# Placement of the prologue-only activation buffers under the down-projection weights, and the pacing of FP4 dequantisation steps in the prologue

A Trainium2 kernel in raw Bass, reviewed for correctness before it was run.

## The reference

~~~python
import numpy as np
import jax
import jax.numpy as jnp
def _softmax(x, axis=-1):
    return jax.nn.softmax(x, axis=axis)
def _gelu(x):
    return jax.nn.gelu(x, approximate=True)
def _silu(x):
    return jax.nn.silu(x)
def _sigmoid(x):
    return jax.nn.sigmoid(x)
def _layernorm(x, axis=-1, eps=1e-05):
    m = jnp.mean(x, axis=axis, keepdims=True)
    v = jnp.var(x, axis=axis, keepdims=True)
    return (x - m) / jnp.sqrt(v + eps)
def _scatter_add(tgt, idx, src, axis=0):
    return tgt.at[idx].add(src)
def _segment_sum(src, seg, n):
    return jax.ops.segment_sum(src, seg, n)
kernel_name = 'mk_adaln_d1_jaxref_r4_ca555a'
def setup_inputs(seed: int=0):
    np.random.seed(seed)
    _w = jnp.asarray
    def _L0_attn_setup():
        import jax, jax.numpy as jnp
        import numpy as np
        B, T, D, R = (8, 512, 512, 4)
        key = jax.random.key(seed)
        ks = jax.random.split(key, 9)
        u = jax.random.normal(ks[0], (B, T, D), dtype=jnp.float32)
        a = 3.0 + 0.2 * jax.random.uniform(ks[1], (D,), dtype=jnp.float32)
        b = 0.02 * jax.random.normal(ks[2], (D,), dtype=jnp.float32)
        c = 0.02 * jax.random.normal(ks[3], (D,), dtype=jnp.float32)
        d = 0.02 * jax.random.normal(ks[4], (D,), dtype=jnp.float32)
        gate_w = jax.random.normal(ks[5], (D, D), dtype=jnp.float32) / np.float32(np.sqrt(D))
        gate_b = jnp.zeros((D,), dtype=jnp.float32)
        d_lr_u = 0.02 * jax.random.normal(ks[6], (D, R), dtype=jnp.float32)
        d_lr_v = 0.02 * jax.random.normal(ks[7], (R, D), dtype=jnp.float32)
        return {'u': u, 'a': a, 'b': b, 'c': c, 'd': d, 'gate_w': gate_w, 'gate_b': gate_b, 'd_lr_u': d_lr_u, 'd_lr_v': d_lr_v}
    _L0_attn_in = _L0_attn_setup()
    def _L0_ffn_setup():
        import jax, jax.numpy as jnp
        import numpy as np
        _FP4_LUT = jnp.array([0.0, 0.5, 1.0, 1.5, 2.0, 3.0, 4.0, 6.0, -0.0, -0.5, -1.0, -1.5, -2.0, -3.0, -4.0, -6.0], dtype=jnp.float32)
        GROUP_SIZE = 128
        EPS = 1e-06
        def _dequant_fp4(packed_i32, scales_f16, group_size):
            out_f, in_p = packed_i32.shape
            w = packed_i32.astype(jnp.uint32)
            shifts = jnp.arange(8, dtype=jnp.uint32) * 4
            nib = w[:, :, None] >> shifts & jnp.uint32(15)
            vals = _FP4_LUT[nib.astype(jnp.int32)].reshape(out_f, in_p * 8)
            s = scales_f16.astype(jnp.float32).T
            s_full = jnp.repeat(s, group_size, axis=1)
            return vals * s_full
        key = jax.random.key(seed)
        k1, k2, k3, k4, k5 = jax.random.split(key, 5)
        B, S, H, I = (4, 512, 512, 1408)
        x = jax.random.normal(k1, (B, S, H), dtype=jnp.float32)
        gate_up_packed = jax.random.randint(k2, (2 * I, H // 8), 0, 2147483647, dtype=jnp.int32)
        gate_up_scales = jax.random.uniform(k3, (H // GROUP_SIZE, 2 * I), dtype=jnp.float32).astype(jnp.float16)
        down_packed = jax.random.randint(k4, (H, I // 8), 0, 2147483647, dtype=jnp.int32)
        down_scales = jax.random.uniform(k5, (I // GROUP_SIZE, H), dtype=jnp.float32).astype(jnp.float16)
        return {'x': x, 'gate_up_packed': gate_up_packed, 'gate_up_scales': gate_up_scales, 'down_packed': down_packed, 'down_scales': down_scales}
    _L0_ffn_in = _L0_ffn_setup()
    _L0_c = _w((lambda *s: np.random.randn(*s).astype(np.float32) * 0.05)(4, 512))
    _L0_wmod = _w((lambda *s: np.random.randn(*s).astype(np.float32) * 0.05)(512, 6 * 512) * 512 ** (-0.5))
    _d = {'L0_attn_u': _L0_attn_in['u'], 'L0_attn_a': _L0_attn_in['a'], 'L0_attn_b': _L0_attn_in['b'], 'L0_attn_c': _L0_attn_in['c'], 'L0_attn_d': _L0_attn_in['d'], 'L0_attn_gate_w': _L0_attn_in['gate_w'], 'L0_attn_gate_b': _L0_attn_in['gate_b'], 'L0_attn_d_lr_u': _L0_attn_in['d_lr_u'], 'L0_attn_d_lr_v': _L0_attn_in['d_lr_v'], 'L0_ffn_gate_up_packed': _L0_ffn_in['gate_up_packed'], 'L0_ffn_gate_up_scales': _L0_ffn_in['gate_up_scales'], 'L0_ffn_down_packed': _L0_ffn_in['down_packed'], 'L0_ffn_down_scales': _L0_ffn_in['down_scales'], 'L0_c': _L0_c, 'L0_wmod': _L0_wmod}
    _x0 = _d['L0_attn_u']
    _d['L0_attn_u'] = jax.random.normal(jax.random.fold_in(jax.random.key(seed), 1), (4, 2048, 512), dtype=_x0.dtype)
    del _x0
    return _d
def reference(L0_attn_u, L0_attn_a, L0_attn_b, L0_attn_c, L0_attn_d, L0_attn_gate_w, L0_attn_gate_b, L0_attn_d_lr_u, L0_attn_d_lr_v, L0_ffn_gate_up_packed, L0_ffn_gate_up_scales, L0_ffn_down_packed, L0_ffn_down_scales, L0_c, L0_wmod):
    def _L0_attn_ref(u, a, b, c, d, gate_w, gate_b, d_lr_u, d_lr_v):
        import jax, jax.numpy as jnp
        import numpy as np
        B, T, D, R = (8, 512, 512, 4)
        Bs, Ts, Ds = u.shape
        rank = d_lr_u.shape[1]
        g = jax.nn.sigmoid(jnp.einsum('btd,ed->bte', u, gate_w) + gate_b)
        u_g = u * g
        aa = jnp.tanh(a)
        u_mean = jnp.mean(u_g, axis=1, keepdims=True)
        d_lr = u_mean @ d_lr_u @ d_lr_v / max(1.0, float(rank))
        d_eff = d + d_lr
        G = jnp.cumprod(jnp.broadcast_to(aa, (Ts, Ds)), axis=0)
        bu = b * u_g
        G_safe = G.at[0].set(jnp.maximum(G[0], 1e-06))
        z = bu / G_safe
        s = G * jnp.cumsum(z, axis=1)
        y = c * s + d_eff * u_g
        return y
    def _L0_ffn_ref(x, gate_up_packed, gate_up_scales, down_packed, down_scales):
        import jax, jax.numpy as jnp
        import numpy as np
        _FP4_LUT = jnp.array([0.0, 0.5, 1.0, 1.5, 2.0, 3.0, 4.0, 6.0, -0.0, -0.5, -1.0, -1.5, -2.0, -3.0, -4.0, -6.0], dtype=jnp.float32)
        GROUP_SIZE = 128
        EPS = 1e-06
        def _dequant_fp4(packed_i32, scales_f16, group_size):
            out_f, in_p = packed_i32.shape
            w = packed_i32.astype(jnp.uint32)
            shifts = jnp.arange(8, dtype=jnp.uint32) * 4
            nib = w[:, :, None] >> shifts & jnp.uint32(15)
            vals = _FP4_LUT[nib.astype(jnp.int32)].reshape(out_f, in_p * 8)
            s = scales_f16.astype(jnp.float32).T
            s_full = jnp.repeat(s, group_size, axis=1)
            return vals * s_full
        I = gate_up_packed.shape[0] // 2
        w_gu = _dequant_fp4(gate_up_packed, gate_up_scales, GROUP_SIZE)
        w_down = _dequant_fp4(down_packed, down_scales, GROUP_SIZE)
        gate_up = jnp.einsum('bsh,oh->bso', x, w_gu)
        gate, up = (gate_up[..., :I], gate_up[..., I:])
        h = jax.nn.silu(gate) * up
        y = jnp.einsum('bsi,hi->bsh', h, w_down)
        rms = jnp.sqrt(jnp.mean(y * y, axis=-1, keepdims=True) + EPS)
        return y / rms
    x = L0_attn_u
    mod = (_silu(L0_c) @ L0_wmod).reshape(L0_c.shape[0], 6, 1, -1)
    sa, ca, ga, sb, cb, gb = (mod[:, 0], mod[:, 1], mod[:, 2], mod[:, 3], mod[:, 4], mod[:, 5])
    ga = (2 * (ga >= 0) - 1) * jnp.maximum(jnp.abs(ga), 0.25)
    gb = (2 * (gb >= 0) - 1) * jnp.maximum(jnp.abs(gb), 0.25)
    h = _layernorm(x, axis=-1) * (1 + ca) + sa
    x = x + ga * _L0_attn_ref(h, L0_attn_a, L0_attn_b, L0_attn_c, L0_attn_d, L0_attn_gate_w, L0_attn_gate_b, L0_attn_d_lr_u, L0_attn_d_lr_v)
    h = _layernorm(x, axis=-1) * (1 + cb) + sb
    x = x + gb * _L0_ffn_ref(h, L0_ffn_gate_up_packed, L0_ffn_gate_up_scales, L0_ffn_down_packed, L0_ffn_down_scales)
    return x
_drawn_inputs = setup_inputs
def setup_inputs(seed=0):
    import zlib
    import numpy as np
    out = dict(_drawn_inputs(seed))
    spreads = {'L0_attn_gate_b': (0.0, 2.0)}
    factors = {'L0_attn_a': 8.0,
     'L0_attn_b': 8.0,
     'L0_attn_c': 8.0,
     'L0_attn_d': 8.0,
     'L0_attn_gate_w': 8.0,
     'L0_attn_d_lr_u': 64.0,
     'L0_attn_d_lr_v': 64.0}
    for name, (base, spread) in spreads.items():
        noise = np.random.default_rng([zlib.crc32(name.encode()), seed]).standard_normal(out[name].shape)
        drawn = base * np.exp(spread * noise) if base else spread * noise
        out[name] = jnp.asarray(drawn.astype(out[name].dtype))
    for name, factor in factors.items():
        out[name] = (out[name] * factor).astype(out[name].dtype)
    return out
~~~

## The kernel before

This version passed the check below.

Parts that the change does not touch are left out, as marked.

~~~python
import numpy as np
import concourse.bass as bass
from concourse import mybir
from contextlib import ExitStack
F32 = mybir.dt.float32
F32R = mybir.dt.float32r
F16 = mybir.dt.float16
I32 = mybir.dt.int32
ALU = mybir.AluOpType
ACT = mybir.ActivationFunctionType
P = 128
def adaln_block_kernel(nc, u, a, b, c, d, gate_w, gate_b, d_lr_u, d_lr_v,
                       gu_packed, gu_scales, dn_packed, dn_scales, cond, wmod, out):
    NB, T, D = u.shape
    HID = gu_packed.shape[0] // 2
    RANK = d_lr_u.shape[1]
    NMOD = wmod.shape[1] // D
    TOK = 512
    NSUB = TOK // P
    TPB = T // TOK
    DC = D // P
    NCH = HID // P
    WPG = P // 8
    SHIFT_UP = 2.0 ** 14
    LN_EPS = 1e-5
    RMS_EPS = 1e-6
    SA, CA, GA, SB, CB, GB = range(6)
    xv = u.rearrange("b (j s p) d -> (b j) s p d", p=P, s=NSUB)
    ov = out.rearrange("b (j s p) d -> (b j) s p d", p=P, s=NSUB)
    ug_dram = nc.dram_tensor("ug_scratch", [NB * TPB, P, DC, TOK], F32).ap()
    xn_dram = nc.dram_tensor("xnew_scratch", [NB * TPB, NSUB, P, D], F32).ap()
    gb_dram = nc.dram_tensor("gb_scratch", [NB, D], F32).ap()
    with ExitStack() as ctx:
        def sb(name, shape, dt, scope=ctx):
            return scope.enter_context(nc.sbuf_tensor(name, shape, dt))
        def pb(name):
            return ctx.enter_context(nc.psum_tensor(name, [P, 512], F32))
        def sem(name):
            return ctx.enter_context(nc.semaphore(name))
        W1 = sb("gu_w1", [P, DC, 2 * HID], F32R)
        W2 = sb("gu_w2", [P, DC, 2 * HID], F32R)
        WG = sb("gate_wT", [P, DC, D], F32)
        chan = sb("chan", [P, DC, TOK], F32)
        xa = sb("xa", [P, 2, D], F32)
        xb = sb("xb", [P, 2, D], F32)
        two = sb("two", [P, 2, D], F32)
        ugo = sb("ugo", [P, 2, TOK], F32)
        ident = sb("ident", [P, P], F32)
        vec = sb("vec", [P, 5, DC], F32)
        modT = sb("modT", [P, NB, 5, DC], F32)
        modA = sb("modA", [P, 2, DC], F32)
        modP = sb("modP", [P, 2, DC], F32)
        coef = sb("coef", [P, 2, DC], F32)
        usum = sb("usum", [P, DC, TPB], F32)
        umean = sb("umean", [P, DC], F32)
        lru = sb("lru", [P, DC, RANK], F32)
        lrv = sb("lrv", [P, DC, RANK], F32)
        lrp = sb("lrp", [P, DC, RANK], F32)
        carry = sb("carry", [P, DC], F32)
        stat = sb("stat", [P, 4, 6], F32)
        mvA = sb("mvA", [P, 2, 2], F32)
        mvP = sb("mvP", [P, 2, 2], F32)
        rsA = sb("rsA", [P, 2, 2], F32)
        rsP = sb("rsP", [P, 2, 2], F32)
        ssq = sb("ssq", [P, NSUB], F32)
        rms = sb("rms", [P, NSUB, 2], F32)
        consts = sb("consts", [P, 3], F32)
        k_pow = consts[:, 0:1]
        k_eps = consts[:, 1:3]
        vecs = sb("vecs", [P, 5, DC], F32)
        aa = vecs[:, 0, :]
        f0 = vecs[:, 1, :]
        bc_ = vecs[:, 2, :]
        dlr = vecs[:, 3, :]
        deff = vecs[:, 4, :]
        cT = sb("cT", [P, DC, NB], F32)
        crow, csig = xb[0:NB, 0, :], xb[0:NB, 1, :]
        with ExitStack() as early:
            wm = sb("wm", [P, 2, DC, D], F32, early)
            mrow = sb("mrow", [NB, NMOD * D], F32, early)
            mtmp = sb("mtmp", [NB, D], F32, early)
            chan_b = sb("chan_b", [P, DC, TOK], F32, early)
            xa_b = sb("xa_b", [P, 2, D], F32, early)
            gwr = chan_b
        V1 = sb("dn_w1", [P, NCH, D], F32R)
        V2 = sb("dn_w2", [P, NCH, D], F32R)
        with ExitStack() as early:
            gpk = sb("gu_words", [P, 2 * NCH, D // 8], I32, early)
            dpk = sb("dn_words", [P, DC, HID // 8], I32, early)
            scl = sb("scales", [P, 2, 2 * HID], F16, early)
            raw = sb("raw", [P, 2, 512], F32, early)
            nib = sb("nib", [P, 2 * HID], I32, early)
            ident16 = sb("ident16", [P, P], F16, early)
        X1 = sb("ffn_x1", [P, DC, TOK], F32R)
        X2 = sb("ffn_x2", [P, DC, TOK], F32R)
        S = sb("silu_up", [P, 2, TOK], F32)
        H1 = sb("h1", [P, 2, TOK], F32R)
        H2 = sb("h2", [P, 2, TOK], F32R)
        ysc = sb("y_scaled", [P, 2, D], F32)
        gbB = sb("gb_rows", [P, D], F32)
        yo = [ugo[:, 0, :], ugo[:, 1, :], ysc[:, 0, :], ysc[:, 1, :]]
        fin = [xb[:, 0, :], xb[:, 1, :], two[:, 0, :], two[:, 1, :]]
        bank = [pb("bank0"), pb("bank1")]
        gps = pb("gate_ps")
        ups = pb("up_ps")
        yps = [pb(f"y_ps{s}") for s in range(NSUB)]
        dq_banks = [ups] + yps[0:2]
        xT_banks = yps[2:4]
        NDQ = len(dq_banks)
        modps = gps
        S_ = {n: sem(n) for n in """
            cond_in vec_in lr_in gw_in gpk_in dpk_in ident_ok const_ok
            csig_ok silu_ok cT_mm cT_ok mod_mm mod_row modt_mm modt_ok mod_fix gb_saved
            gw_mm gw_ok gw_dve vec_tanh vec_fix
            dq_mm dq_top dq_nib dq_raw dq_w1 dq_w2
            a_stat a_mv a_eps a_rstd a_norm xT_mm hT_ok modA_ok gate_mm gate_sig ug_done
            um_done lr_mm lr_prod lr_sum d_eff d_tmp coef_ok
            p_first p_scan carry_ok p_mul yT_ok yT_mm x_new p_stat p_mv p_eps p_rstd p_norm hT2_mm modP_ok x_next
            x1_ok x2_ok g_mm u_mm sig_ok gs_ok h_ok h1_ok h2_ok d_mm
            y_mm sq_ok rms_a rms_ok y_used out_ok gb_in
        """.split()}
        wm_in = [sem(f"wm_in{i}") for i in range(2)]
        scl_in = [sem(f"scl_in{i}") for i in range(2)]
        xa_in = [sem(f"xa_in{i}") for i in range(2)]
        xab_in = [sem(f"xab_in{i}") for i in range(2)]
        xb_in = [sem(f"xb_in{i}") for i in range(2)]
        fin_in = [sem(f"fin_in{i}") for i in range(NSUB)]
        ug_out = [sem(f"ug_out{i}") for i in range(2)]
        ug_in = sem("ug_in")
        xn_out = [sem(f"xn_out{i}") for i in range(2)]
        y_out = [sem(f"y_out{i}") for i in range(NSUB)]
        START = 1
        STARTED = {"dve": [S_[k] for k in ("gs_ok", "h_ok", "y_used")],
                   "pool": [S_[k] for k in ("out_ok", "h2_ok")],
                   "pe": [S_[k] for k in ("y_mm", "d_mm")], "sp": y_out, "act": [S_["sq_ok"]]}
        def early_tile(m):
            return isinstance(m, int) and m < TPB
        def rows_of(m, s):
            return (xa_b if early_tile(m) and s >= 2 else xa)[:, s % 2, :]
        def hT_of(m):
            return chan_b if early_tile(m) and m % 2 else chan
        def rows_in(eng, m, s):
            if early_tile(m):
                eng.wait_ge((xab_in if s >= 2 else xa_in)[s % 2], 16 * m + 16)
            else:
                eng.wait_ge(xa_in[s % 2], 32 * m - 16 * TPB + 16 * (s // 2) + 16)
        GROUPS = [("gu", g, 1) for g in range(DC)] + [("dn", c_, min(4, NCH - c_)) for c_ in range(0, NCH, 4)]
        FIXES = 4
        UNITS = []
        for gi, (kind, c0, nc_) in enumerate(GROUPS):
            if kind == "gu":
                UNITS += [(gi, o, min(4, 2 * NCH - o), kind, c0, P * o) for o in range(0, 2 * NCH, 4)]
            else:
                UNITS += [(gi, c_, DC, kind, c0 + c_, 0) for c_ in range(nc_)]
        NU = len(UNITS)
        GROUP_END = [sum(1 for x in UNITS if x[0] <= gi) for gi in range(len(GROUPS))]
        def dq_blocks(uu):
            gi, b0, nb_, kind, ch, col = UNITS[uu]
            n_ = GROUPS[gi][2]
            v = nib[:, :].bitcast(F16)
            for i in range(nb_):
                blk = b0 + i if kind == "gu" else i * n_ + b0
                yield v[:, 2 * P * blk + 1:2 * P * (blk + 1):2]
        def dq_dst(uu, which):
            gi, b0, nb_, kind, ch, col = UNITS[uu]
            w = (W1, W2) if kind == "gu" else (V1, V2)
            return w[which][:, ch, col:col + P * nb_]
        MODS = [CA, SA, GA, GB, CB, SB]
        PROLOGUE = []
        todo, unpacked = list(range(NU)), set()
        def some(n_, may_unpack=True):
            steps = []
            while todo and len(steps) < n_:
                first = todo[0] == 0 or UNITS[todo[0]][0] != UNITS[todo[0] - 1][0]
                if first and UNITS[todo[0]][0] not in unpacked:
                    if not may_unpack:
                        break
                    unpacked.add(UNITS[todo[0]][0])
                    steps.append(("unpack", UNITS[todo[0]][0]))
                else:
                    steps.append(("dq", todo.pop(0)))
            return steps
        MOD_STEPS = {0: [("mod", 2)], 1: [("fix", 2), ("modT", 2)], 2: [("mod", 3)], 3: [("fix", 3), ("mod", 4)],
                     4: [("modT", 4), ("mod", 5)], 5: [("modT", 5)]}
        PROLOGUE += [("xT", 0, s) for s in range(NSUB)] + some(2)
        for m in range(TPB):
            for e in range(DC):
                if m + 1 < TPB and m:
                    PROLOGUE += [("xT", m + 1, e)]
                PROLOGUE += some(1)
                if m == 0 and e == 0:
                    PROLOGUE += [("norm", 1, 0)]
                if m == 0 and e == 2:
                    PROLOGUE += [("norm", 1, 1)]
                if e == 0 and 1 < m + 1 < TPB:
                    PROLOGUE += [("norm", m + 1, 1)]
                if e == DC - 1 and m + 2 < TPB:
                    PROLOGUE += [("norm", m + 2, 0)]
                PROLOGUE += [("gate", m, e)] + MOD_STEPS.get(DC * m + e, [])
                if m == 0:
                    PROLOGUE += [("xT", 1, e)]
                PROLOGUE += some(1, may_unpack=False)
        PROLOGUE += [("sum", 0)] + some(2) + [("deff", 0)]
        for e in range(DC):
            PROLOGUE += [("scan", e)] + some(1, may_unpack=False)
        PROLOGUE += [("yT", 0), ("yT", 1)] + some(1) + [("yT", 2)] + some(1) + [("hT2", 0), ("yT", 3)]
        PROLOGUE += some(2) + [("hT2", 1)] + some(1) + [("hT2", 2)] + some(1) + [("hT2", 3)] + some(2 * NU)
        MOD_T = [0, 1] + [x[1] for x in PROLOGUE if x[0] == "modT"]
        A_ORDER = [("xT", 0), ("xT", 1), ("xT", 2), ("xT", 3), ("gate", 0), ("gate", 1), ("gate", 2), ("gate", 3)]
        P_ORDER = [("yT", 0), ("yT", 1), ("yT", 2), ("hT2", 0), ("yT", 3), ("hT2", 1), ("hT2", 2), ("hT2", 3)]
        def freed(eng, piece, m, r, bt):
            kind, s = piece
            if kind == "xT":
                eng.wait_ge(S_["hT_ok"], 4 * m + s + 1)
            elif kind == "gate":
                eng.wait_ge(S_["gate_sig"], 4 * m + s + 1)
            elif kind == "lr":
                eng.wait_ge(S_["lr_prod"], bt + 1)
            elif kind == "yT":
                eng.wait_ge(S_["x_new"], 4 * r + s + 1)
            else:
                eng.wait_ge(S_["x_next"], 4 * r + s + 1)
        class Banks:
            def __init__(self, banks=bank):
                self.hist, self.banks = [], banks
            def take(self, eng, piece, m=None, r=None, bt=None):
                if len(self.hist) >= 2:
                    freed(eng, *self.hist[-2])
                if piece[0] == "lr":
                    self.hist[-2] = (piece, m, r, bt)
                    return self.banks[0]
                self.hist.append((piece, m, r, bt))
                return self.banks[(len(self.hist) - 1) % 2]
        def bank_of(piece, j, with_a):
            order = {"xT": A_ORDER, "gate": A_ORDER, "lr": [piece]}.get(piece[0], P_ORDER)
            return bank[order.index(piece) % 2]
        block = ctx.enter_context(nc.Block())
        @block.sync
        def _(sp):
            for first in STARTED["sp"]:
                sp.sem_inc(first, START)
            wmv = wmod.rearrange("(k p) (i d) -> i p k d", p=P, d=D)
            def load_mod(t):
                if t >= 2:
                    sp.wait_ge(S_["mod_mm"], t - 1)
                sp.dma_start(wm[:, t % 2, :, :], wmv[MODS[t]]).then_inc(wm_in[t % 2], 16)
            def load_scales(gi):
                kind, c0, n_ = GROUPS[gi]
                if gi >= 2:
                    sp.wait_ge(S_["dq_raw"], GROUP_END[gi - 2])
                if kind == "gu":
                    src, size = gu_scales[c0:c0 + 1, :], 2 * HID
                else:
                    src, size = dn_scales[c0:c0 + n_, :].rearrange("g o -> (g o)").unsqueeze(0), n_ * D
                sp.dma_start(scl[:, gi % 2, 0:size], src.broadcast_to([P, size])).then_inc(scl_in[gi % 2], 16)
            def load_x_attn(m, s):
                if early_tile(m):
                    if m:
                        sp.wait_ge(S_["xT_mm"], 4 * m + s - 3)
                    arrived = xab_in if s >= 2 else xa_in
                else:
                    sp.wait_ge(S_["xT_mm"], 4 * m + s - 1)
                    arrived = xa_in
                sp.dma_start(rows_of(m, s), xv[m, s, :, :]).then_inc(arrived[s % 2], 16)
            sp.dma_start(crow, cond).then_inc(S_["cond_in"], 16)
            load_mod(0)
            load_mod(1)
            for s in range(NSUB):
                load_x_attn(0, s)
            sp.dma_start(gwr[:, :, :], gate_w.rearrange("(c p) d -> p c d", p=P)).then_inc(S_["gw_in"], 16)
            gsrc = gu_packed.rearrange("(c w j) k -> j w c k", w=WPG, j=8)
            for j in range(8):
                sp.dma_start(gpk[WPG * j:WPG * (j + 1), :, :], gsrc[j]).then_inc(S_["gpk_in"], 16)
            load_scales(0)
# ... lines 275 to 318 left out
            def store_out(n, s):
                sp.wait_ge(S_["out_ok"], START + 4 * n + s + 1)
                sp.dma_start(ov[n, s, :, :], fin[s]).then_inc(y_out[s], 16)
            def prep(r, m, first=False):
                load_ug(r, m)
                load_x_prep(r, 0, first)
                load_x_prep(r, 1, first)
                for s in range(NSUB):
                    store_x_new(r, s)
                    if s < 2:
                        load_x_prep(r, s + 2, first)
            for item in PROLOGUE:
                kind, q = item[0], item[1]
                if kind == "xT" and q < TPB - 1:
                    load_x_attn(q + 1, item[2])
                if kind == "mod" and q < NMOD - 1:
                    load_mod(q + 1)
                if kind == "modT" and q == 4:
# ... lines 337 to 351 left out
            def step(n, j, with_a, with_p):
                m, r = n + TPB, n + 1
                if j == 0:
                    if not isinstance(n, int) or n > 0:
                        sp.wait_ge(S_["out_ok"], START + 4 * n)
                    sp.wait_ge(S_["dq_w2"], NU)
                    sp.wait_ge(S_["gb_saved"], 16)
                    bt = n // TPB if isinstance(n, int) else (n_batch[0])
# ... lines 360 to 369 left out
                if with_p:
                    prep(r, m if with_a else None, first=False)
                for s in range(NSUB):
                    load_x_final(n, s, r if with_p else None)
# ... lines 374 to 381 left out
            for j in range(TPB):
                step(TPB * (NB - 1) + j, j, False, j < TPB - 1)
            for s in range(NSUB):
                sp.wait_ge(y_out[s], START + 16 * NB * TPB)
# ... lines 386 to 390 left out
        def _(pool):
# ... lines 392 to 413 left out
            def final(n):
                for s in range(NSUB):
# ... lines 416 to 419 left out
                    nc.gpsimd.tensor_tensor(rms[:, s, 1:2], rms[:, s, 0:1], k_pow[:, :],
                                            ALU.pow).then_inc(S_["rms_ok"], 1)
            def dq_low(uu):
                pool.wait_ge(S_["dq_w1"], uu + 1)
                nc.gpsimd.tensor_tensor(dq_dst(uu, 1), raw[:, uu % 2, 0:P * UNITS[uu][2]], dq_dst(uu, 0).bitcast(F32),
                                        ALU.subtract).then_inc(S_["dq_w2"], 1)
            def chunk_h2(n, i):
                q = NCH * n + i
                pool.wait_ge(S_["h1_ok"], q + 1)
                nc.gpsimd.tensor_tensor(H2[:, i % 2, :], S[:, i % 2, :], H1[:, i % 2, :].bitcast(F32),
                                        ALU.subtract).then_inc(S_["h2_ok"], 1)
            for s in range(NSUB):
                rstd_a(0, s)
            for item in PROLOGUE:
                kind, q = item[0], item[1]
                if kind == "norm":
# ... lines 436 to 443 left out
            def step(n, j, with_a, with_p):
                for i in range(NCH):
                    if with_a and i in (0, 1):
                        rstd_a(n + TPB, 2 * i)
# ... lines 448 to 464 left out
            for j in range(TPB):
                step(TPB * (NB - 1) + j, j, False, j < TPB - 1)
        @block.scalar
        def _(act):
# ... lines 469 to 491 left out
                if e < 2:
                    if isinstance(m, int):
                        if m:
                            act.wait_ge(S_["ug_done"], 4 * m + e - 1)
                    else:
                        act.wait_ge(y_out[2 + e], START + 16 * (m - TPB))
                        act.wait_ge(S_["hT2_mm"], 4 * (m - TPB) + 4)
                else:
                    act.wait_ge(S_["ug_done"], 4 * m + e - 1)
                nc.scalar.activation(two[:, e % 2, :], bank_of(("gate", e), 0, True)[:, :], ACT.Sigmoid,
                                     bias=vec[:, 4, e:e + 1]).then_inc(S_["gate_sig"], 1)
            def h_evac(r, s, j_r, ffn_before):
                if j_r == 0 and s == 0:
                    batch_cols(modP, (SB, CB), bt_of(r), "modP_ok")
                act.wait_ge(S_["hT2_mm"], 4 * r + s + 1)
                src = bank_of(("hT2", s), 0, True)
                for c_ in range(DC):
                    ins = nc.scalar.activation(chan[:, c_, P * s:P * (s + 1)], src[:, P * c_:P * (c_ + 1)],
                                               ACT.Identity, bias=modP[:, 0, c_:c_ + 1], scale=modP[:, 1, c_:c_ + 1])
                ins.then_inc(S_["x_next"], 1)
            def split_x(r, c_, ffn_before):
                if c_ == 0:
                    act.wait_ge(S_["x_next"], 4 * r + 4)
                    if ffn_before:
                        act.wait_ge(S_["u_mm"], NCH * r)
                nc.scalar.activation(X1[:, c_, :], chan[:, c_, :], ACT.Copy).then_inc(S_["x1_ok"], 1)
            def chunk_sig(n, i):
                q = NCH * n + i
                act.wait_ge(S_["g_mm"], q + 1)
                act.wait_ge(S_["h2_ok"], START + (q - 1 if i else q))
                if i == 1:
                    act.wait_ge(S_["sq_ok"], START + 4 * n)
                nc.scalar.activation(S[:, i % 2, :], gps[:, :], ACT.Sigmoid, scale=SHIFT_UP).then_inc(S_["sig_ok"], 1)
            def chunk_h1(n, i):
                q = NCH * n + i
                act.wait_ge(S_["h_ok"], START + q + 1)
                if i == 0:
                    act.wait_ge(S_["y_mm"], START + 4 * n)
                else:
                    act.wait_ge(S_["d_mm"], START + (NCH - 1) * n + i - 1)
                nc.scalar.activation(H1[:, i % 2, :], S[:, i % 2, :], ACT.Copy).then_inc(S_["h1_ok"], 1)
            def final(n):
                act.wait_ge(S_["h2_ok"], START + NCH * n + NCH - 1)
                for s in range(NSUB):
                    act.wait_ge(S_["y_mm"], START + 4 * n + s + 1)
                    if s:
                        act.wait_ge(S_["sq_ok"], START + 4 * n + s)
                    nc.scalar.activation(S[:, 1, :], yps[s][:, :], ACT.Square, scale=float(D) ** -0.5,
                                         accum_out=ssq[:, s:s + 1]).then_inc(S_["sq_ok"], 1)
            cur = {}
            def bt_of(t):
                return t // TPB if isinstance(t, int) else cur["bt"] + 1
            act.wait_ge(S_["cond_in"], 16)
            nc.scalar.activation(csig, crow, ACT.Sigmoid).then_inc(S_["csig_ok"], 1)
            act.wait_ge(S_["cT_mm"], 1)
            nc.scalar.activation(cT[:, :, :], bank[0][:, 0:DC * NB].rearrange("p (c b) -> p c b", b=NB),
                                 ACT.Copy).then_inc(S_["cT_ok"], 1)
            def mod(t):
                i = MODS[t]
                act.wait_ge(S_["mod_mm"], t + 1)
                dst, src = mrow[:, D * i:D * (i + 1)], modps[0:NB, :]
                if i in (SB, CB):
                    dst = dst.rearrange("b (c j w) -> b c w j", j=8, w=WPG)
                    src = src.rearrange("b (c w j) -> b c w j", j=8, w=WPG)
                nc.scalar.activation(dst, src, ACT.Identity,
                                     bias=1.0 if i in (CA, CB) else 0.0).then_inc(S_["mod_row"], 1)
            def mod_T(t):
                act.wait_ge(S_["modt_mm"], MOD_T.index(t) + 1)
                nc.scalar.activation(modT[:, :, MODS[t], :],
                                     modps[:, 0:DC * NB].rearrange("p (c b) -> p b c", b=NB),
                                     ACT.Copy).then_inc(S_["modt_ok"], 1)
            def dq(uu):
                if uu == GROUP_END[DC - 1]:
                    act.wait_ge(S_["gb_saved"], 16)
                if uu == GROUP_END[DC]:
                    act.wait_ge(S_["ug_done"], 4 * TPB)
                    act.wait_ge(S_["xT_mm"], 4 * TPB)
                act.wait_ge(S_["dq_raw"], uu + 1)
                nc.scalar.activation(dq_dst(uu, 0), raw[:, uu % 2, 0:P * UNITS[uu][2]],
                                     ACT.Copy).then_inc(S_["dq_w1"], 1)
            mod(0)
            mod_T(0)
            mod(1)
            mod_T(1)
            for k in range(DC):
                act.wait_ge(S_["gw_mm"], k + 1)
                nc.scalar.activation(WG[:, k, :], bank[k % 2][:, :], ACT.Copy).then_inc(S_["gw_ok"], 1)
            act.wait_ge(S_["vec_in"], 80)
            nc.scalar.activation(aa[:, :], vec[:, 0, :], ACT.Tanh).then_inc(S_["vec_tanh"], 1)
            act.wait_ge(S_["modt_ok"], 2)
            for item in PROLOGUE:
                kind, q = item[0], item[1]
                if kind == "xT":
                    x_evac(q, item[2], q, None)
                elif kind == "gate":
                    gate_sig(q, item[2])
                elif kind == "dq":
                    dq(q)
                elif kind == "mod":
                    mod(q)
                elif kind == "modT":
                    mod_T(q)
                elif kind == "hT2":
                    if q == 0:
                        act.wait_ge(S_["modt_ok"], len(MOD_T))
                    h_evac(0, q, 0, False)
            act.wait_ge(S_["dq_w2"], NU)
            for c_ in range(DC):
                split_x(0, c_, False)
            def step(n, j, with_a, with_p):
                m, r = n + TPB, n + 1
                for i in range(NCH):
                    chunk_sig(n, i)
                    chunk_h1(n, i)
                    if with_a:
                        if i in (1, 2):
                            for s in (2 * i - 2, 2 * i - 1):
                                x_evac(m, s, j, 4 * n + 4)
                        if i in (3, 4):
                            for e in (2 * i - 6, 2 * i - 5):
                                gate_sig(m, e)
                    if with_p:
                        for s in {8: (0,), 9: (1,), 10: (2, 3)}.get(i, ()):
                            h_evac(r, s, (j + 1) % TPB, True)
                if with_p:
                    for c_ in range(DC):
                        split_x(r, c_, True)
                final(n)
            with act.Fori(0, NB - 1) as bt:
                cur["bt"] = bt
                for j in range(TPB):
                    step(TPB * bt + j, j, True, True)
            for j in range(TPB):
                step(TPB * (NB - 1) + j, j, False, j < TPB - 1)
        @block.vector
        def _(dve):
            for first in STARTED["dve"]:
                dve.sem_inc(first, START)
            def norm_rows(m, h):
                s0 = 2 * h
                k = 4 * m + s0
                dve.wait_ge(S_["a_norm"], k)
                dve.wait_ge(S_["a_mv"], k)
                rows_in(dve, m, s0)
                nc.vector.bn_stats(stat[:, 0, :], rows_of(m, s0)).then_inc(S_["a_stat"], 1)
                rows_in(dve, m, s0 + 1)
                dve.wait_ge(S_["a_stat"], k + 1)
# ... lines 639 to 681 left out
            def scan(r, e, j):
# ... lines 683 to 696 left out
                if j == 0:
# ... lines 698 to 700 left out
                    dve.wait_ge(S_["p_first"], 4 * bt + e + 1)
                    nc.vector.tensor_tensor_scan(st[:, 1:TOK], aa[:, e:e + 1].broadcast_to([P, TOK - 1]),
                                                 chan[:, e, 1:TOK], st[:, 0:1], ALU.mult, ALU.add
                                                 ).then_inc(S_["p_scan"], 1)
                else:
                    dve.wait_ge(S_["carry_ok"], 4 * (r - 1) + e + 1)
                    nc.vector.tensor_tensor_scan(st, aa[:, e:e + 1].broadcast_to([P, TOK]), chan[:, e, :],
                                                 carry[:, e:e + 1], ALU.mult, ALU.add).then_inc(S_["p_scan"], 1)
                dve.wait_ge(S_["p_scan"], k + 1)
                nc.vector.tensor_copy(carry[:, e:e + 1], st[:, TOK - 1:TOK]).then_inc(S_["carry_ok"], 1)
                nc.vector.tensor_scalar(chan[:, e, :], chan[:, e, :], coef[:, 1, e:e + 1], None,
                                        ALU.mult).then_inc(S_["p_mul"], 1)
# ... lines 713 to 756 left out
            def chunk_h(n, i, between=None):
                q = NCH * n + i
                s_ = S[:, i % 2, :]
                dve.wait_ge(S_["sig_ok"], q + 1)
# ... lines 761 to 807 left out
            def dq_unpack(gi):
# ... lines 809 to 811 left out
                else:
                    if gi == DC:
                        dve.wait_ge(S_["dpk_in"], 16)
                    dve.wait_ge(S_["dq_mm"], GROUP_END[gi - 1])
                if kind == "gu":
                    words = gpk[:, :, WPG * c0:WPG * (c0 + 1)]
# ... lines 818 to 828 left out
                nc.vector.tensor_scalar(nib[:, 0:size], nib[:, 0:size], -0x72000000, None,
                                        ALU.bitwise_and).then_inc(S_["dq_nib"], 1)
            def dq(uu):
                gi, b0, nb_, kind, ch, col = UNITS[uu]
                if uu >= 2:
                    dve.wait_ge(S_["dq_w2"], uu - 1)
                part = gi
                at = col if kind == "gu" else D * (ch - GROUPS[gi][1])
                dve.wait_ge(scl_in[part % 2], 16 * (part // 2) + 16)
                dve.wait_ge(S_["dq_mm"], uu + 1)
                scale, dst = scl[:, part % 2, at:at + P * nb_], raw[:, uu % 2, 0:P * nb_]
                val = dq_banks[uu % NDQ][:, :].bitcast(F16)[:, 0:P * nb_]
                if kind == "gu":
                    scale = scale.rearrange("p (c w j) -> p c j w", w=WPG, j=8)
# ... lines 843 to 845 left out
            cur["which"] = "p"
            for item in PROLOGUE:
                kind, q = item[0], item[1]
                if kind == "norm":
# ... lines 850 to 876 left out
            def step(n, j, bt, with_a, with_p):
                m, r = n + TPB, n + 1
                cur["bt_p"] = bt + 1 if j == TPB - 1 else bt
                for i in range(NCH):
                    if i == 0 and j:
                        chunk_h(n, i, between=lambda: final(n - 1, bt, (NSUB - 1,)))
# ... lines 883 to 916 left out
            for j in range(TPB):
                step(TPB * (NB - 1) + j, j, NB - 1, False, j < TPB - 1)
        @block.tensor
        def _(pe):
# ... lines 921 to 966 left out
            def project(dst, col, n, first, done):
                for k in range(DC):
                    if first:
                        pe.wait_ge(S_["x1_ok"], 4 * n + k + 1)
                    for w in (W1, W2):
                        nc.tensor.matmul(dst[:, :], w[:, k, col:col + P], X1[:, k, :],
                                         start=(k == 0 and w is W1), stop=False)
                for k in range(DC):
                    if first:
                        pe.wait_ge(S_["x2_ok"], 4 * n + k + 1)
                    ins = nc.tensor.matmul(dst[:, :], W1[:, k, col:col + P], X2[:, k, :],
                                           start=False, stop=(k == DC - 1))
                ins.then_inc(S_[done], 1)
            def down(n, i):
                q = NCH * n + i
                pe.wait_ge(S_["h1_ok"], q + 1)
                if i == 0:
                    pe.wait_ge(S_["y_used"], START + 4 * n)
                for s in range(NSUB):
                    for v in (V1, V2):
                        nc.tensor.matmul(yps[s][:, :], H1[:, i % 2, P * s:P * (s + 1)], v[:, i, :],
                                         start=(i == 0 and v is V1), stop=False)
                pe.wait_ge(S_["h2_ok"], START + q + 1)
                for s in range(NSUB):
                    ins = nc.tensor.matmul(yps[s][:, :], H2[:, i % 2, P * s:P * (s + 1)], V1[:, i, :],
                                           start=False, stop=(i == NCH - 1))
                    if i == NCH - 1:
                        ins.then_inc(S_["y_mm"], 1)
                if i < NCH - 1:
                    ins.then_inc(S_["d_mm"], 1)
            pe.wait_ge(S_["ident_ok"], 2)
# ... lines 998 to 1035 left out
            pe.wait_ge(S_["gw_ok"], DC)
            def dq(uu):
                gi, b0, nb_, kind, ch, col = UNITS[uu]
                if uu >= NDQ:
                    pe.wait_ge(S_["dq_raw"], uu - NDQ + 1)
                pe.wait_ge(S_["dq_nib"], gi + 1)
                dst = dq_banks[uu % NDQ][:, :].bitcast(F16)
                for i, blk in enumerate(dq_blocks(uu)):
                    ins = nc.tensor.transpose(dst[:, P * i:P * (i + 1)], blk, ident16[:, :])
                ins.then_inc(S_["dq_mm"], 1)
            bk, bk_xT = Banks(), Banks(xT_banks)
            for item in PROLOGUE:
                kind, q = item[0], item[1]
                if kind == "xT":
# ... lines 1050 to 1063 left out
                elif kind == "hT2":
                    h_T(bk, 0, q)
            pe.wait_ge(S_["dq_w2"], NU)
            SLOT = {1: [("xT", 0), ("xT", 1)], 2: [("xT", 2), ("xT", 3)], 3: [("gate", 0), ("gate", 1)],
                    4: [("gate", 2), ("gate", 3)], 5: [("lr", 0)],
# ... lines 1069 to 1077 left out
            def step(bk, n, j, bt, with_a, with_p):
                for i in range(NCH):
                    q = NCH * n + i
                    pe.wait_ge(S_["gs_ok"], START + q)
                    project(gps, P * i, n, i == 0, "g_mm")
# ... lines 1083 to 1089 left out
                    for p in ps[1:]:
                        piece(bk, p, n, bt)
                down(n, NCH - 1)
            with pe.Fori(0, NB - 1) as bt:
                bk.hist = [(("hT2", 2), None, TPB * bt, None), (("hT2", 3), None, TPB * bt, None)]
# ... lines 1095 to 1098 left out
            for j in range(TPB):
                step(bk, TPB * (NB - 1) + j, j, NB - 1, False, j < TPB - 1)
_INS = ['L0_attn_u', 'L0_attn_a', 'L0_attn_b', 'L0_attn_c', 'L0_attn_d', 'L0_attn_gate_w', 'L0_attn_gate_b',
        'L0_attn_d_lr_u', 'L0_attn_d_lr_v', 'L0_ffn_gate_up_packed', 'L0_ffn_gate_up_scales',
        'L0_ffn_down_packed', 'L0_ffn_down_scales', 'L0_c', 'L0_wmod']
def kernel(**inputs):
# ... lines 1105 to 1107 left out
    from concourse.bass_utils import run_bass_kernel_spmd as _run
    nc = _bacc.Bacc("TRN2", target_bir_lowering=False, num_devices=1)
    arrays, args = {}, []
    for name in _INS:
        a = _np.ascontiguousarray(inputs[name])
        arrays[f"in_{name}_dram"] = a
        args.append(nc.dram_tensor(f"in_{name}_dram", a.shape, _mybir.dt.from_np(a.dtype), kind="ExternalInput").ap())
    shape = tuple(inputs['L0_attn_u'].shape)
    args.append(nc.dram_tensor("out_0_dram", shape, _mybir.dt.from_np(_np.dtype('float32')), kind="ExternalOutput").ap())
# ... lines 1117 to 1120 left out
~~~

## The change

The prologue's second activation buffers, `chan_b` and `xa_b`, share SBUF with the down weights `V1`/`V2`. A spacer moves them to the very end of that region, so that one more down chunk can be dequantised before the first batch's attention inputs are finished with. `FIRST_UNDER_END` names the first unit that lands on them and carries the wait. The prologue then issues an extra dequantisation step after every odd gate from the second tile on, filling idle time on the engines and shortening the tail before the main loop.

~~~diff
--- before.py
+++ after.py
@@ -78,8 +78,10 @@
         with ExitStack() as early:
             wm = sb("wm", [P, 2, DC, D], F32, early)
             mrow = sb("mrow", [NB, NMOD * D], F32, early)
             mtmp = sb("mtmp", [NB, D], F32, early)
+            at_end = (NCH * 2 * D - 2 * DC * D - NMOD * D - D - DC * TOK - 2 * D)
+            sb("unused", [P, at_end], F32, early)
             chan_b = sb("chan_b", [P, DC, TOK], F32, early)
             xa_b = sb("xa_b", [P, 2, D], F32, early)
             gwr = chan_b
         V1 = sb("dn_w1", [P, NCH, D], F32R)
@@ -152,8 +154,9 @@
                 UNITS += [(gi, o, min(4, 2 * NCH - o), kind, c0, P * o) for o in range(0, 2 * NCH, 4)]
             else:
                 UNITS += [(gi, c_, DC, kind, c0 + c_, 0) for c_ in range(nc_)]
         NU = len(UNITS)
+        FIRST_UNDER_END = NU - NCH + (NCH * D - DC * TOK - 2 * D) // D
         GROUP_END = [sum(1 for x in UNITS if x[0] <= gi) for gi in range(len(GROUPS))]
         def dq_blocks(uu):
             gi, b0, nb_, kind, ch, col = UNITS[uu]
             n_ = GROUPS[gi][2]
@@ -198,9 +201,9 @@
                     PROLOGUE += [("norm", m + 2, 0)]
                 PROLOGUE += [("gate", m, e)] + MOD_STEPS.get(DC * m + e, [])
                 if m == 0:
                     PROLOGUE += [("xT", 1, e)]
-                PROLOGUE += some(1, may_unpack=False)
+                PROLOGUE += some(1 + (m > 0 and e % 2), may_unpack=False)
         PROLOGUE += [("sum", 0)] + some(2) + [("deff", 0)]
         for e in range(DC):
             PROLOGUE += [("scan", e)] + some(1, may_unpack=False)
         PROLOGUE += [("yT", 0), ("yT", 1)] + some(1) + [("yT", 2)] + some(1) + [("hT2", 0), ("yT", 3)]
@@ -560,11 +563,11 @@
                 nc.scalar.activation(modT[:, :, MODS[t], :],
                                      modps[:, 0:DC * NB].rearrange("p (c b) -> p b c", b=NB),
                                      ACT.Copy).then_inc(S_["modt_ok"], 1)
             def dq(uu):
-                if uu == GROUP_END[DC - 1]:
+                if uu == GROUP_END[DC - 1] and uu < FIRST_UNDER_END:
                     act.wait_ge(S_["gb_saved"], 16)
-                if uu == GROUP_END[DC]:
+                if uu == FIRST_UNDER_END:
                     act.wait_ge(S_["ug_done"], 4 * TPB)
                     act.wait_ge(S_["xT_mm"], 4 * TPB)
                 act.wait_ge(S_["dq_raw"], uu + 1)
                 nc.scalar.activation(dq_dst(uu, 0), raw[:, uu % 2, 0:P * UNITS[uu][2]],
~~~

## The check

The check is the build for the chip, then a run in the instruction-level simulator with its race detector on. The run must end, and the outputs must be finite and agree with the reference within bounds. The ways it can end:

A. it passes
B. a data race: two accesses to the same memory (SBUF, PSUM or DRAM) that nothing orders, a PSUM bank conflict among them
C. a semaphore race: a wait that different increments can meet, or an increment or clear that is not ordered with a wait and can change what the wait sees
D. deadlock or hang: instructions wait on each other for ever, whether the build finds the cycle, the simulator stops, or the run times out
E. NaN or inf turns up in an output or on the way
F. wrong values: finite, but they differ from the reference by more than the check allows
G. a read of memory that was never written or still holds another tile's data, or an access out of bounds
H. the build refuses the kernel: no space, an operand or instruction that the hardware rules do not allow, or a check of the builder such as low-precision accumulation
I. the chip stops the program with an error

## The review, before the run

**Sizes.** NB=4, TPB=4, DC=4, NCH=11, D=TOK=512. Each `gu` group has 6 units and the `dn` groups have 4, 4 and 3. So NU=35 and `GROUP_END` = 6, 12, 18, 24, 28, 32, 35.

**Layout: safe.** `at_end` = 11264−4096−3072−512−2048−1024 = 512 floats. In floats from the region's base, `wm` is 0–4096, `mrow` to 7168, `mtmp` to 7680 and the spacer to 8192. `chan_b` then runs to 10240 and `xa_b` to 11264.
- `V1` is 0–5632 and `V2` is 5632–11264. The early scope now ends exactly where `V2` ends, so peak SBUF does not grow.
- `chan_b` starts at `V2` chunk (8192−5632)/512 = 5, and `FIRST_UNDER_END` = 35−11+5 = 29, which is chunk 5. The arithmetic agrees.
- The spacer is never read.

**Units 24–28 over `wm`, `mrow`, `mtmp`: safe.** ACT still waits `gb_saved` at unit 24. By then its own stream has passed `mod(5)` and `mod_T(5)`, whose `mod_mm` and `modt_mm` waits cover the PE reads. Pool's `V2` writes follow through `dq_w1`.

**Units 29–34 over `chan_b` and `xa_b`: memory protected.** `ug_done >= 16` and `xT_mm >= 16` cover the last readers. The open question is whether ACT can ever get past those waits.

**Prologue order, walked through `some()`.** An unpack counts as one step. The second call in each trip may not unpack, and it now asks for two steps when m>0 and e is odd.
- Start: unpack 0, dq 0.
- m=0: dq 1,2 | 3,4 | 5, none | unpack 1, dq 6.
- m=1: dq 7,8 | 9, 10–11 | unpack 2, 12 | 13, 14–15.
- m=2: dq 16,17 | unpack 3, 18–19 | 20,21 | 22, 23 (stops, since group 4 is not unpacked).
- m=3, e=0: unpack 4, `gate(3,0)`, dq 24.
- m=3, e=1: dq 25, `gate(3,1)`, dq 26–27.
- m=3, e=2: unpack 5, `gate(3,2)`, dq 28.
- m=3, e=3: `some(1)` emits **dq 29**, and only then comes `gate(3,3)`.

Under the old pacing the same point was unpack 4, `gate(3,3)`, dq 24. Unit 28, which then held the wait, came well after every gate.

**ACT at dq 29.** ACT walks `PROLOGUE` literally: `elif kind == "gate": gate_sig(q, item[2])` and `elif kind == "dq": dq(q)`. At unit 29 it executes `act.wait_ge(S_["ug_done"], 4 * TPB)`, which is 16.
- `ug_done` rises once per gate piece. `gate_sig` itself waits `4 * m + e - 1` to reuse the two halves of `two`. Sixteen therefore includes piece (3,3).
- The DVE product for (3,3) needs the sigmoid that ACT writes in `gate_sig(3,3)`, the next gate item in ACT's own stream.
- The PSUM page of the Trainium skill says ScalarE's queue is strict FIFO, so ACT cannot step over the wait.
- `ug_done` stays at 15, ACT waits for DVE, and DVE waits for `gate_sig` 16. No other engine supplies either increment.
- The second wait, `xT_mm >= 16`, is harmless: `xT(3,3)` stands in trip m=2, e=3.

**Earlier stalls checked.**
- DVE unpack 5 needs `dq_mm` 28, and PE has done units 24–27.
- DVE dq 29 needs `dq_w2` 28, which Pool supplies after ACT's dq 27.
- PE dq 29 needs `dq_raw` 27.
- None blocks first, so the run reaches the cycle. Everything before it looks ordered, so a race report ahead of the hang is unlikely.

**Numerics.** Operands, scales and instruction forms are unchanged.

**Least trusted place.** `if uu == FIRST_UNDER_END:` in ACT's `dq`, taken with `some(1 + (m > 0 and e % 2), may_unpack=False)`. The wait was moved one unit later, but the new pacing adds enough steps to put that unit ahead of the last gate. Making the prologue hold unit 29 until after `gate(3,3)` would remove the cycle.

A 4%, B 2%, C 1%, D 90%, E 0.5%, F 0.5%, G 1%, H 0.5%, I 0.5%.

Forecast: D.

## The result

The version deadlocked.

~~~text
DeadlockException: Deadlock detected!
simulate(): machine quiescent with 25 timeline(s) still parked — deadlock:
  core 0 I-1066: parked on SemWait { wait: SyncWait { sync_type: semaphore, id: 127, ant_name: Some("dq_w1"), wait_mode: sem_ge_imm, wait_value: Some(30), wait_reg: None }, receive_overhead_ns: 35 }
  core 0 I-1068: parked on DeviceAcquire { device: Engine { engine: Pool, component: WAIT_STAGE }, role: OTHER, parts: DeviceParts { mask: 65535, mode: 0 } }
  core 0 I-1070: parked on DeviceAcquire { device: Engine { engine: Pool, component: WAIT_STAGE }, role: OTHER, parts: DeviceParts { mask: 65535, mode: 0 } }
  core 0 I-1072: parked on DeviceAcquire { device: Engine { engine: Pool, component: WAIT_STAGE }, role: OTHER, parts: DeviceParts { mask: 65535, mode: 0 } }
  core 0 I-1074: parked on DeviceAcquire { device: Engine { engine: Pool, component: WAIT_STAGE }, role: OTHER, parts: DeviceParts { mask: 65535, mode: 0 } }
  core 0 I-1076: parked on DeviceAcquire { device: Engine { engine: Pool, component: WAIT_STAGE }, role: OTHER, parts: DeviceParts { mask: 65535, mode: 0 } }
  core 0 I-1078: parked on DeviceAcquire { device: Engine { engine: Pool, component: WAIT_STAGE }, role: OTHER, parts: DeviceParts { mask: 65535, mode: 0 } }
  core 0 I-1080: parked on DeviceAcquire { device: Engine { engine: Pool, component: WAIT_STAGE }, role: OTHER, parts: DeviceParts { mask: 65535, mode: 0 } }
  core 0 I-1082: parked on DeviceAcquire { device: Engine { engine: Pool, component: WAIT_STAGE }, role: OTHER, parts: DeviceParts { mask: 65535, mode: 0 } }
  core 0 I-1090: parked on DeviceAcquire { device: Engine { engine: Pool, component: ISSUE_QUEUE }, role: OTHER, parts: DeviceParts { mask: 65535, mode: 0 } }
  core 0 I-164: parked on SemWait { wait: SyncWait { sync_type: semaphore, id: 139, ant_name: Some("ug_done"), wait_mode: sem_ge_imm, wait_value: Some(16), wait_reg: None }, receive_overhead_ns: 0 }
  core 0 I-2121: parked on SemWait { wait: SyncWait { sync_type: semaphore, id: 139, ant_name: Some("ug_done"), wait_mode: sem_ge_imm, wait_value: Some(16), wait_reg: None }, receive_overhead_ns: 4 }
  core 0 I-3847: parked on SemWait { wait: SyncWait { sync_type: semaphore, id: 138, ant_name: Some("gate_sig"), wait_mode: sem_ge_imm, wait_value: Some(16), wait_reg: None }, receive_overhead_ns: 11 }
  core 0 I-6162: parked on DeviceAcquire { device: Engine { engine: PE, component: WAIT_STAGE }, role: OTHER, parts: DeviceParts { mask: 65535, mode: 0 } }
  core 0 I-6162: parked on SemWait
~~~

## The repair

A later version passed the same check. Against the failing version:

~~~diff
--- before.py
+++ after.py
@@ -174,18 +174,20 @@
         def some(n_, may_unpack=True):
             steps = []
             while todo and len(steps) < n_:
                 first = todo[0] == 0 or UNITS[todo[0]][0] != UNITS[todo[0] - 1][0]
                 if first and UNITS[todo[0]][0] not in unpacked:
                     if not may_unpack:
                         break
                     unpacked.add(UNITS[todo[0]][0])
                     steps.append(("unpack", UNITS[todo[0]][0]))
+                elif todo[0] >= FIRST_UNDER_END and ("gate", TPB - 1, DC - 1) not in PROLOGUE:
+                    break
                 else:
                     steps.append(("dq", todo.pop(0)))
             return steps
         MOD_STEPS = {0: [("mod", 2)], 1: [("fix", 2), ("modT", 2)], 2: [("mod", 3)], 3: [("fix", 3), ("mod", 4)],
                      4: [("modT", 4), ("mod", 5)], 5: [("modT", 5)]}
         PROLOGUE += [("xT", 0, s) for s in range(NSUB)] + some(2)
         for m in range(TPB):
             for e in range(DC):
                 if m + 1 < TPB and m:
~~~

## Why

**The fault.** Two lines meet in the prologue. The pacing line `PROLOGUE += some(1 + (m > 0 and e % 2), may_unpack=False)` pulls dequantisation units earlier. The wait in ACT's `dq`, `if uu == FIRST_UNDER_END:`, needs every attention tile of the first batch to be finished.

**Which unit waits.** NCH is 11, DC is 4 and D and TOK are 512, which gives NU = 35. `FIRST_UNDER_END` is 35 − 11 + (11·512 − 4·512 − 2·512) // 512 = 29.

**Where unit 29 lands.** Counting `some()` from the start, with an unpack taken as one step, gives:
- m=0 ends with dq 6.
- m=1 ends with dq 15.
- m=2 ends with dq 23.
- m=3, e=0: unpack 4, `gate(3,0)`, dq 24.
- m=3, e=1: dq 25, `gate(3,1)`, dq 26 and 27.
- m=3, e=2: unpack 5, `gate(3,2)`, dq 28.
- m=3, e=3: dq 29, then `gate(3,3)`.

**The cycle, in code order.** ACT walks `PROLOGUE` item by item. Its `dq(29)` holds `act.wait_ge(S_["ug_done"], 4 * TPB)`, a wait for 16. The next gate item behind it is `gate_sig(3, 3)`, whose `then_inc(S_["gate_sig"], 1)` is the sixteenth increment. ACT waits for `ug_done` 16. The producer of the last `ug_done` waits for `gate_sig` 16. ACT cannot reach that sigmoid before its own wait is met.

**The tool's text.** It shows both sides: a wait on `ug_done` with value 16 and one on `gate_sig` with value 16. It also shows a wait on `dq_w1` with value 30. That is `pool.wait_ge(S_["dq_w1"], uu + 1)` for unit 29, so ACT had finished units 0 to 28 and stopped exactly at 29. The Pool lines after it queue behind that wait.

**Which part of the change matters.** Under the old pacing, `gate(3,3)` came before dq 24, so neither the old wait at unit 28 nor the new one at 29 would stand in front of it. Under the new pacing, unit 28 also precedes `gate(3,3)`, so the old wait would have closed a like cycle one unit earlier. These two mixed versions were not run. The spacer and `at_end` are not the cause: `chan_b` does begin under chunk 5 of `V2`, which is unit 29.

**The repair.** In `some()`, `elif todo[0] >= FIRST_UNDER_END and ("gate", TPB - 1, DC - 1) not in PROLOGUE:` followed by `break` holds back unit 29 and all later ones until the last gate is in the list. At m=3, e=3 the first call now yields nothing. `gate(3,3)` is appended, and the second call emits dq 29 and 30. ACT then issues the last sigmoid before it waits. This cures the order rather than silencing a check: the wait that protects `chan_b` and `xa_b` stays, and so does the faster pacing before unit 29. Every line of the repair belongs to it.

**Not settled.** The message names no engine for its semaphore waits. The order of the instruction numbers matches the order of the blocks (sync, gpsimd, scalar, vector, tensor). That suggests I-164 is SP, I-2121 is ACT and I-3847 is DVE, but this is inference. The code that increments `ug_done` is left out, and PE's wait is cut off in the text.

## On a chip

A chip would hang as well, because the sigmoid stands behind the wait in ACT's own stream and nothing else supplies the sixteenth `gate_sig`. This rests on the code, and on the Trainium skill's page "Debugging Trainium Hangs", which lists an unsatisfiable set of semaphore waits as a cause of hangs. No chip run is shown.

## The review in hindsight

The review was right, and the deciding step was to write out the list that `some()` builds. It did not stop at the layout arithmetic, which is correct and would have given a false sense of safety. The line "`some(1)` emits **dq 29**, and only then comes `gate(3,3)`" places the waiter before the holder in one engine's stream. The run agrees: Pool is parked on `dq_w1` 30, and the two other values named, `ug_done` 16 and `gate_sig` 16, are the ones the review predicted.

There is one small gap. The review says the wait "was moved one unit later, but the new pacing adds enough steps". Its list does put dq 28 ahead of `gate(3,3)`, but it does not draw from this that the old wait at unit 28 would have been caught too. That conclusion would have singled out the pacing as the cause.

## What to carry to other kernels

When a change moves work earlier in a list that several engines walk in order, list the new sequence and find each item that waits for a total such as "all tiles done". Check that every item of the same engine which feeds that total stands before the wait. A wait that protects reused memory can be right in address and count and still deadlock through its place in the stream. If the schedule is generated, put the ordering rule into the generator, as the repair does.
